# A change to a kernel

A Trainium2 kernel in raw Bass. Each change is traced through the code before it is run; then its result is given, and at the end why.

## The inputs

From the reference program:

~~~python
kernel_name = 'mk_decoder_postln_d1_seqx_r4_838ca9'
~~~

The reference program's inputs, by name, type and shape:

~~~text
x: float32 [2, 512, 1024]
ctx_4096: float32 [2, 1024, 1024]
L0_attn_in_proj_w: float32 [1024, 4096]
L0_attn_conv_w: float32 [2048, 4]
L0_attn_conv_b: float32 [2048]
L0_attn_x_proj_w: float32 [96, 2048]
L0_attn_dt_proj_w: float32 [2048, 64]
L0_attn_dt_bias: float32 [2048]
L0_attn_A_log: float32 [2048, 16]
L0_attn_D_param: float32 [2048]
L0_attn_out_proj_w: float32 [1024, 2048]
L0_attn_dt_ln_w: float32 [64]
L0_attn_B_ln_w: float32 [16]
L0_attn_C_ln_w: float32 [16]
L0_xattn_Wq: float32 [1536, 1024]
L0_xattn_Wk: float32 [384, 1024]
L0_xattn_Wv: float32 [384, 1024]
L0_xattn_Wo: float32 [1024, 1536]
L0_ffn_w1: float32 [3584, 1024]
L0_ffn_w1_scale: float32 [28, 8]
L0_ffn_w3: float32 [3584, 1024]
L0_ffn_w3_scale: float32 [28, 8]
L0_ffn_w2: float32 [1024, 3584]
L0_ffn_w2_scale: float32 [8, 28]
~~~

## The kernel

This version passes the check below. Parts that the changes do not touch are left out, as marked.

~~~python
from collections import namedtuple
from collections import namedtuple
from contextlib import ExitStack
import numpy as np
import concourse.bass as bass
from concourse import mybir
F32 = mybir.dt.float32
F32R = mybir.dt.float32r
ALU = mybir.AluOpType
ACT = mybir.ActivationFunctionType
AX_X = mybir.AxisListType.X
P = 128
B, L, H = 2, 512, 1024
TOK = B * L
HT = H // P
DIN, NS, R, KC = 2048, 16, 64, 4
IT = DIN // P
# ... lines 18 to 22 left out
S = CTX + L
# ... lines 24 to 28 left out
BASE = 16640
TOP = 229344
LINE = 512
class Phase:
# ... lines 33 to 36 left out
    def sem(self, name):
        self.sems.append(self.nc.alloc_semaphore(name))
        return self.sems[-1]
    def release(self):
        left = sorted(s.num for s in self.sems)
        while left:
            n = 1
            while n < len(left) and left[n] == left[0] + n:
                n += 1
            self.nc.sync.sem_clear(range(left[0], left[0] + n))
            left = left[n:]
# ... lines 48 to 50 left out
class Arena:
    def __init__(self, nc, phase, at=BASE):
        self.nc, self.phase, self.at = nc, phase, at
    def __call__(self, name, shape, dt=F32):
        size = 4
        for n in shape[1:]:
            size *= n
        size = (size + 31) // 32 * 32
        assert self.at + size <= TOP, (self.phase, name, self.at + size - TOP)
        t = self.nc.alloc_sbuf_tensor_at(f"{self.phase}_{name}", list(shape), dt, offset=self.at)
        self.at += size
        return t
    def align(self):
        self.at += (BASE - self.at) % LINE
        return self
def f32(ap):
    return ap.bitcast(F32)
def three_passes(nc, out, w_hi, w_lo, x_hi, x_lo, start, stop):
# ... lines 69 to 76 stand in the diff
        def sem(n):
            return res.sem("step_" + n)
        self.nc, self.d = nc, d
        last = Arena(nc, "step", TOP - 4 * B * IT * L + 4 * 4 * 2 * L)
        self.a_hi, self.a_lo = ([last(f"{n}{s}", [P, L], F32R) for s in range(2)] for n in ("a_hi", "a_lo"))
        self.a, self.gate = ([last(f"{n}{s}", [P, L]) for s in range(2)] for n in ("a", "gate"))
        w0, w_hi0, w_lo0 = last("w0", [P, H]), last("w_hi0", [P, H], F32R), last("w_lo0", [P, H], F32R)
        self.w = [w0, last("w1", [P, H])]
        assert last.at <= TOP - 4 * B * IT * L + 4 * 4 * 2 * L + 4 * HT * TOK
        self.rest = last
        low = Arena(nc, "step", TOP - 4 * B * IT * L)
        self.wraw = [low("wraw0", [P, HT, KV * HD])]
        self.w_hi = [w_hi0, low("w_hi1", [P, H], F32R)]
        assert low.at <= TOP - 4 * B * IT * L + 4 * 4 * 2 * L
# ... lines 91 to 96 left out
    def load(self, sp, n):
# ... lines 98 to 101 left out
        sp.dma_start(self.gate[s][:], self.d["z"][IT + n]).then_inc(self.a_ld[s], 16)
        sp.dma_start(self.w[s][:], self.d["w_out"][n]).then_inc(self.w_ld[s], 16)
    def silu(self, act, n):
        s = n % 2
        act.wait_ge(self.a_ld[s], 32 * (n // 2 + 1))
        self.nc.scalar.activation(self.gate[s][:], self.gate[s][:], ACT.Silu).then_inc(self.silu_done, 1)
    def product(self, pool, n):
        s = n % 2
        pool.wait_ge(self.silu_done, n + 1)
        self.nc.gpsimd.tensor_tensor(self.a[s][:], self.a[s][:], self.gate[s][:], ALU.mult).then_inc(self.gated, 1)
# ... lines 112 to 125 left out
class FirstLoads:
    FROM, KT, KH = 112 * 1024, NH * HD // P, NH * HD // P // 2
    HEAD = B * NH - 6
    def __init__(self, nc, res):
        at = Arena(nc, "first", BASE + self.FROM)
        self.wo = at("wo", [P, self.KH, P])
        at = Arena(nc, "first", BASE + self.FROM + 4 * 2 * TOK)
        self.a = at("a", [P, self.KT, L])
        assert at.at <= BASE + self.FROM + 4 * HT * TOK
        at = Arena(nc, "first", BASE + self.FROM - 4 * self.KH * P)
# ... lines 136 to 141 left out
def mamba_in(nc, res, d, ps_all, scan):
    def at(k):
        return Arena(nc, "in", BASE + 1024 * k)
    def sem(n):
        return res.sem("in_" + n)
    NX = B * IT
    NF = 2 * B
    NT = NX + NF
    NG = NX // 2
    BG = NG // B
    FIRST_GROUP = IT + 2
    NW, NX3 = 3, 3
    xc = nc.alloc_sbuf_tensor_at("xc", [P, NX, L], F32, offset=TOP - 4 * NX * L)
# ... lines 155 to 160 left out
    acc = [mid(f"acc{s}", [P, L]) for s in range(2)]
    xc_hi = [mid(f"xc_hi{s}", [P, L], F32R) for s in range(NX3)]
    xc_lo = [mid(f"xc_lo{s}", [P, L], F32R) for s in range(NX3)]
    ssm, sq, rms = (mid(n, [E, L]) for n in ("ssm", "sq", "rms"))
    dtr = mid("dtr", [R + 1, L])
    cw, cb = mid("cw", [P, IT, KC]), mid("cb", [P, IT])
# ... lines 167 to 190 stand in the diff
    main_done, conv_step, left = sem("main_done"), sem("conv_step"), sem("left")
    xc_done, xc_hi_done, xc_lo_done, xc_lo_pool = sem("xc_done"), sem("xc_hi_done"), sem("xc_lo_done"), sem("xc_lo_pool")
    xpw_hi_done, xpw_done, xproj_done = sem("xpw_hi_done"), sem("xpw_done"), sem("xproj_done")
    ssm_done, sq_done, ms_done = sem("ssm_done"), sem("sq_done"), sem("ms_done")
    rms_done, rr_done, n_done, bc_done = sem("rms_done"), sem("rr_done"), sem("n_done"), sem("bc_done")
    dt_mm, abs_done, e_done, l_done = sem("dt_mm"), sem("abs_done"), sem("e_done"), sem("l_done")
    t_done, c_done, r_done, dt_done, u_done = sem("t_done"), sem("c_done"), sem("r_done"), sem("dt_done"), sem("u_done")
    ps_t = ps_all[:, 2:4]
    IN_PSUM = BG
    BY_POOL = range(IT, NX - 2)
    def uses(i):
        return sum(place[n] == place[i] for n in range(i + 1))
    def last_use(i):
        return max((n for n in range(i) if place[n] == place[i]), default=None)
    def stored(eng, i):
        eng.wait_ge(dt_st[place[i]], 16 * uses(i))
    def slot(n):
# ... lines 208 to 213 stand in the diff
                sp.wait_ge(main_done, n - NW + 1 if n < NT - 1 else NX + 2)
            sp.dma_start(w[slot(n)][:], d["w_in"][w_tile(n)]).then_inc(w_ld[slot(n)], 16)
        def load_x(b, k):
# ... lines 217 to 223 stand in the diff
        def store_bc(b):
            sp.wait_ge(bc_done, b + 1)
            sp.dma_start(d["bc"][b], bcn).then_inc(bc_st, 16)
# ... lines 227 to 235 stand in the diff
        load_w(1)
        sp.dma_start(cw[:], d["conv_w"]).then_inc(conv_ld, 16)
        sp.dma_start(cb[:], d["conv_b"]).then_inc(conv_ld, 16)
        load_w(2)
# ... lines 240 to 245 left out
        scan.load_parameters(sp)
        for n in range(NX):
            if n + NW < NT - 1:
                load_w(n + NW)
            if n < HT:
                load_x(1, n)
            group, step = divmod(n - FIRST_GROUP, 4)
            i = 2 * group
            if group >= 0 and step == 3:
# ... lines 255 to 310 stand in the diff
                act.wait_ge(main_done, n - NW + 1 if n < NT - 1 else NX + 2)
            act.wait_ge(w_ld[slot(n)], 16 * (n // NW + 1 + (n == NT - 1)))
            nc.scalar.activation(w_hi[slot(n)][:], w[slot(n)][:], ACT.Copy).then_inc(w_hi_done, 1)
# ... lines 314 to 316 left out
        def silu(n):
            act.wait_ge(conv_step, KC * (n + 1))
            nc.scalar.activation(xc[:, n], acc[n % 2][:], ACT.Silu).then_inc(xc_done, 1)
        def round_xc(n):
            act.wait_ge(xc_done, n + 1)
            if n >= NX3:
                act.wait_ge(xproj_done, n - NX3 + 1)
            nc.scalar.activation(xc_hi[n % NX3][:], xc[:, n], ACT.Copy).then_inc(xc_hi_done, 1)
        def squares(b):
            act.wait_ge(xproj_done, IT * (b + 1))
            if b:
                act.wait_ge(bc_done, b)
                act.wait_ge(bc_st, 16 * b)
# ... lines 330 to 334 left out
        def exponentials(i):
            act.wait_ge(dt_mm, i + 1)
            if i < 2:
                act.wait_ge(main_done, IT)
            else:
                act.wait_ge(c_done, i - 1)
                act.wait_ge(l_done, i - 1)
            nc.scalar.activation(ee[i % 2][:], ps_x[i], ACT.Abs).then_inc(abs_done, 1)
            act.wait_ge(abs_done, i + 1)
            nc.scalar.activation(ee[i % 2][:], ee[i % 2][:], ACT.Exp, scale=-1.0).then_inc(e_done, 1)
        def logarithm(i):
            act.wait_ge(e_done, i + 1)
            if i >= IN_PSUM + 2:
                act.wait_ge(r_done, i - 1)
            elif i >= 2:
                act.wait_ge(dt_done, i - 1)
            nc.scalar.activation(ll[i % 2][:], ee[i % 2][:], ACT.Ln, bias=1.0).then_inc(l_done, 1)
# ... lines 352 to 356 left out
        for n in range(NX):
# ... lines 358 to 362 left out
            if group >= 0 and step == 0:
                for i in range(2):
                    logarithm(2 * group + i)
# ... lines 366 to 376 left out
            if group >= 0 and step == 0:
                for i in range(2):
                    exponentials(2 * group + i)
        gate(act, 0)
        round_w(NX + 2)
        squares(1)
# ... lines 383 to 404 stand in the diff
            dve.wait_ge(main_done, n + 1)
            if n >= 2:
                dve.wait_ge(xc_done, n - 1)
            nc.vector.tensor_scalar(at[:], main_bank[n], cw[:, m, KC - 1:KC], cb[:, m:m + 1],
                                    ALU.mult, ALU.add).then_inc(conv_step, 1)
            for s in range(1, KC):
                dve.wait_ge(conv_step, KC * n + s)
                nc.vector.scalar_tensor_tensor(at[:, s:], main_bank[n][:, :L - s], cw[:, m, KC - 1 - s:KC - s], at[:, s:],
                                               ALU.mult, ALU.add).then_inc(conv_step, 1)
        def rest_xc(n):
            dve.wait_ge(xc_hi_done, n + 1)
            nc.vector.tensor_tensor(xc_lo[n % NX3][:], xc[:, n], f32(xc_hi[n % NX3][:]),
# ... lines 417 to 420 left out
        def normalize(b):
# ... lines 422 to 425 left out
            if b:
                dve.wait_ge(dt_mm, BG)
            nc.vector.scalar_tensor_tensor(dtr[0:R], ssm[0:R], lnw[0:R, 0:1], sq[0:R], ALU.mult, ALU.mult).then_inc(n_done, 1)
            nc.vector.scalar_tensor_tensor(bcn, bcn, lnw[R:E, 0:1], sq[R:E], ALU.mult, ALU.mult).then_inc(bc_done, 1)
        def remainder(i):
            dve.wait_ge(e_done, i + 1)
            if i >= IN_PSUM:
                dve.wait_ge(dt_done, i)
                nc.vector.tensor_scalar(ps_t, ee[i % 2][:], 1.0, -1.0, ALU.add, ALU.add).then_inc(t_done, 1)
                dve.wait_ge(t_done, i + 1)
                nc.vector.tensor_tensor(ps_t, ee[i % 2][:], ps_t, ALU.subtract).then_inc(c_done, 1)
                return
            place_free(i)
            nc.vector.tensor_scalar(dd[i][:], ee[i % 2][:], 1.0, -1.0, ALU.add, ALU.add).then_inc(t_done, 1)
            dve.wait_ge(t_done, i + 1)
            nc.vector.tensor_tensor(dd[i][:], ee[i % 2][:], dd[i][:], ALU.subtract).then_inc(c_done, 1)
        def place_free(i):
# ... lines 443 to 450 stand in the diff
                place_free(i)
            r = dd[i] if i >= IN_PSUM else ll[i % 2]
            nc.vector.scalar_tensor_tensor(r[:], ps_x[i], 0.0, ll[i % 2][:], ALU.max, ALU.add).then_inc(r_done, 1)
        def total(i):
            dve.wait_ge(r_done, i + 1)
            dve.wait_ge(c_done, i + 1)
            c = ps_t if i >= IN_PSUM else ll[i % 2][:]
            nc.vector.tensor_tensor(dd[i][:], dd[i][:], c, ALU.add).then_inc(dt_done, 1)
# ... lines 459 to 465 left out
        for n in range(NX):
# ... lines 467 to 481 left out
            if i == BG - 2:
# ... lines 483 to 494 left out
        remainder(BG - 2)
        ramp(BG - 2)
        normalize(1)
        remainder(BG - 1)
        ramp(BG - 1)
        for i in range(BG - 2, BG):
            total(i)
        for i in range(IN_PSUM, NG):
# ... lines 503 to 505 left out
    def gpsimd(pool):
# ... lines 507 to 509 left out
        def rest_xc(n):
            pool.wait_ge(xc_hi_done, n + 1)
            nc.gpsimd.tensor_tensor(xc_lo[n % NX3][:], xc[:, n], f32(xc_hi[n % NX3][:]),
# ... lines 513 to 522 stand in the diff
            rest_w(n + 2)
            group, step = divmod(n - FIRST_GROUP, 4)
            if n < NX and group >= 0 and step == 3:
                product(2 * group)
            if n < NX and group > 0 and step == 0:
                product(2 * group - 1)
# ... lines 529 to 538 stand in the diff
    def main(pe, n, between=None, at=0):
        b = n // IT if n < NX else B - 1
        if n == 0:
            pe.wait_ge(w_lo_first, 1)
        else:
# ... lines 544 to 549 stand in the diff
            if n % IT == 0 and n < NX:
                pe.wait_ge(x_lo_done[b], k + 1)
            if between is not None and k == at:
                between()
# ... lines 554 to 561 stand in the diff
            if n in BY_POOL:
                pe.wait_ge(xc_lo_pool, n - IT + 1)
            else:
                pe.wait_ge(xc_lo_done, n + 1 if n < IT else n + 1 - len(BY_POOL))
            pe.wait_ge(xpw_done, 1)
            three_passes(nc, ps_xp[b], xpw_hi[:, m], xpw_lo[:, m], xc_hi[n % NX3][:], xc_lo[n % NX3][:],
                         m == 0, m == IT - 1).then_inc(xproj_done, 1)
# ... lines 569 to 572 left out
        def dt_product(i):
            b = i // BG
# ... lines 575 to 577 left out
            if b and i < BG + 2:
                pe.wait_ge(rms_done, B)
                pe.wait_ge(ssm_done, B)
                pe.wait_ge(r_done, BG - 1)
            elif b:
                if i == BG + 2:
# ... lines 584 to 589 stand in the diff
                last = nc.tensor.matmul(ps_x[i][:, n], dtw[:, 2 * i % IT + n], dtr[:], start=True, stop=True)
            last.then_inc(dt_mm, 1)
        def products(group):
            for i in range(2):
                dt_product(2 * group + i)
        for n in range(NX):
# ... lines 596 to 598 left out
            if n == IT + 1:
                main(pe, n, lambda: mean_squares(0), 2)
            elif n == FIRST_GROUP:
                main(pe, n, lambda: products(0), 4)
            else:
                main(pe, n)
# ... lines 605 to 608 left out
            elif n >= 2:
                xproj(n - 2)
        main(pe, NX)
        xproj(NX - 2)
        xproj(NX - 1)
        main(pe, NX + 1, lambda: mean_squares(1), 2)
        for i in range(BG, BG + 2):
# ... lines 616 to 623 stand in the diff
    NIT = B * IT
    CG = 4
    CW = P // CG
# ... lines 627 to 631 left out
    KW = KV * HD
# ... lines 633 to 653 left out
    assert slot <= NSUM
# ... lines 655 to 659 left out
    def at(k):
        return Arena(nc, "scan", BASE + 1024 * k)
    late = TOP - 4 * B * IT * L
    wk, wv = at(0)("wk", [P, HT, KW]), at(12)("wv", [P, HT, KW])
    cx = [at(24)("cx0", [P, HT, TOKS]), Arena(nc, "scan", at(112).at + 64)("cx1", [P, HT, TOKS])]
    ya = at(0)("ya", [P, IT, L])
    zs = Arena(nc, "scan", at(112).at + 64)("zs", [P, GN, L])
# ... lines 667 to 674 left out
    dbx_at = Arena(nc, "scan", at(96).at + 64)
    dbx = [dbx_at(f"dbx{s}", [P, 2 * L]) for s in range(SL)]
    par = Arena(nc, "scan", late - 6 * 1024)
# ... lines 678 to 681 left out
    assert par.at <= late and small.at <= at(72).at
    last = Arena(nc, "scan", late)
# ... lines 684 to 687 left out
    ps_a = [ps_all[:, m:m + 2].rearrange("p n l -> p (n l)") for m in (0, 6, 4)]
    ps_y, ps_x = ps_all[:, 2], ps_all[:, 3]
# ... lines 690 to 700 left out
    wk_ld, k_mm, kb_done = sem("wk_ld"), sem("k_mm"), sem("kb_done")
# ... lines 702 to 711 left out
    z_st = [sem(f"z_st{s}") for s in range(2)]
# ... lines 713 to 715 left out
    EARLY = 3
# ... lines 717 to 724 left out
    def load_spread(sp, tile, src, done):
        for a in range(CG):
            sp.dma_start(tile[a * CW:(a + 1) * CW], src.rearrange("(c d) l -> d c l", c=CG)).then_inc(done, 16)
    def load_rows(sp, b):
        for tile, row, done in ((b_bc[b], 0, b_ld[b]), (c_bc[b], NS, c_ld[b])):
            for a in range(CG):
                r = row + NB * a
                sp.dma_start(tile[a * CW:(a + 1) * CW], d["bc"][b, r:r + NB].partition_broadcast(CW)).then_inc(done, 16)
    def load_parameters(sp):
        sp.dma_start(a_exp[:], d["a_log"]).then_inc(par_ld, 16)
# ... lines 735 to 740 stand in the diff
        load_spread(sp, u[it % 2], d["u"][it], u_ld[it % 2])
    def load_xs(sp, it):
        sp.dma_start(xs[it % 2][:], d["xc"][it]).then_inc(xs_ld[it % 2], 16)
    def load_chunk(eng, c):
        eng.dma_start(cx[c % 2][:], d["ctx"][c // 2][:, :, (c % 2) * TOKS:(c % 2 + 1) * TOKS]).then_inc(cx_ld[c % 2], 16)
    def load_wz(eng, q):
        eng.dma_start(wz[q % ZC][:], d["w_in"][IT + gate_tile(q)[1]]).then_inc(wz_ld[q % ZC], 16)
    def load_wc(eng, m):
        eng.dma_start(wc[m % 2][:], d["w_out_t"][m]).then_inc(wc_ld[m % 2], 16)
    def product(pool, n):
        it, k = divmod(n, NK)
# ... lines 752 to 758 left out
        nc.gpsimd.tensor_tensor(dbx[n % SL][:].rearrange("p (h l) -> p h l", h=2), u[it % 2][:, c:c + 2],
                                b_bc[b][:, k // 2].unsqueeze(1).to_broadcast([P, 2, L]),
                                ALU.mult).then_inc(dbx_ready, 1)
    def sync(sp, before, free_early):
        def store(it):
            sp.wait_ge(epi_done, it + 1)
            sp.dma_start(d["y"][it], yb[it % 2][:]).then_inc(y_st[it % 2], 16)
        def load_gated(g):
# ... lines 767 to 782 stand in the diff
                    load_wz(sp, q)
            if it == 4:
                free_early()
                load_rows(sp, 1)
            if it + 2 < NIT:
                sp.wait_ge(a_ready, 3 * NK * (it + 1))
                load_dt(sp, it + 2)
                sp.wait_ge(dbx_ready, NK * (it + 1))
                load_u(sp, it + 2)
                sp.wait_ge(xs_done, it + 1)
                load_xs(sp, it + 2)
# ... lines 794 to 811 left out
        for s in range(2):
# ... lines 813 to 815 left out
            sp.wait_ge(z_st[s], 16 * (NZ + HT) // 2)
    def scalar(act, before):
# ... lines 818 to 835 left out
        def store_z(i, of):
            act.wait_ge(z_st[i % 2], 16 * (i // 2))
            nc.scalar.activation(zb[i % 2][:], ps_x, ACT.Copy).then_inc(zb_done, 1)
            act.wait_ge(zb_done, i + 1)
            act.dma_start(of, zb[i % 2][:]).then_inc(z_st[i % 2], 16)
# ... lines 841 to 851 left out
        def load_gates(g):
            if g:
                act.wait_ge(ya_done, GN * g)
            for i in range(2):
                act.wait_ge(z_st[i], 16 * GN * (g + 1) // 2)
            act.dma_start(zs[:], d["z"][GN * g:GN * (g + 1)].rearrange("i p l -> p i l")).then_inc(zs_ld, 16)
        def silu(g):
# ... lines 859 to 864 stand in the diff
        copy_out = {"z": copy_gate, "k": store_keys, "v": store_values, "o": copy_out_product}
        def free_a(n):
# ... lines 867 to 876 left out
        for n in range(NP):
            it, k = divmod(n, NK)
            if k == 0:
# ... lines 880 to 887 stand in the diff
                    load_chunk(act, q // KF + 2)
            group, step = divmod(n - GATE_FIRST, GATE_EVERY)
# ... lines 890 to 898 left out
            else:
                act.wait_ge(before.r_done, IT - 2 + n)
# ... lines 901 to 915 left out
    def vector(dve):
        def times_c(n):
# ... lines 918 to 920 left out
            nc.vector.tensor_tensor(g[n % SG][:].rearrange("p (h l) -> p h l", h=2),
                                    ps_a[n % SA].rearrange("p (h l) -> p h l", h=2),
                                    c_bc[n // (NP // B)][:, n % NK // 2].unsqueeze(1).to_broadcast([P, 2, L]),
                                    ALU.mult).then_inc(g_ready, 1)
        for n in range(NP):
# ... lines 926 to 930 left out
            nc.vector.tensor_tensor_scan(out[:], ps_a[n % SA], dbx[n % SL][:], 0.0, ALU.mult, ALU.add).then_inc(scanned, 1)
# ... lines 932 to 938 left out
    def gpsimd(pool):
        def times_c(n):
# ... lines 941 to 944 left out
            nc.gpsimd.tensor_tensor(v, v, c_bc[b][:, n % NK // 2].unsqueeze(1).to_broadcast([P, 2, L]),
                                    ALU.mult).then_inc(g_pool, 1)
        def gate(i):
            pool.wait_ge(ya_ld[i // GN], 16)
            pool.wait_ge(zs_done, i // GN + 1)
            nc.gpsimd.tensor_tensor(ya[:, i], ya[:, i], zs[:, i % GN], ALU.mult).then_inc(ya_done, 1)
        for n in range(NP):
            if n >= EARLY:
                product(pool, n)
# ... lines 954 to 956 left out
            if 0 <= group < IT // GN and 0 < step - GATE_EVERY // 2 <= GN:
                gate(GN * group + step - GATE_EVERY // 2 - 1)
        for n in range(steps.AHEAD):
            steps.product(pool, n)
    def tensor(pe, before):
# ... lines 962 to 966 left out
        def free_x(kind, q):
            done = {o: sum(unit[0] == o and end < ENDS[kind, q] for unit, end in ENDS.items()) for o in "kvzo"}
            if done["z"] + done["o"]:
                pe.wait_ge(zb_done, done["z"] + done["o"])
            if done["k"]:
                pe.wait_ge(kb_done, done["k"])
            if done["v"]:
                pe.wait_ge(vb_done, done["v"])
        def key_unit(q, ks):
            c, i = divmod(q, KF)
            if i == 0:
                pe.wait_ge(wk_ld, 16)
                pe.wait_ge(cx_ld[c % 2], 16 * (c // 2 + 1))
            for k in ks:
                last = nc.tensor.matmul(ps_x[:, 0:TOKS], wk[:, k, i * P:(i + 1) * P], cx[c % 2][:, k], start=k == 0, stop=k == HT - 1)
# ... lines 982 to 999 left out
                last = nc.tensor.matmul(ps_x, wc[m % 2][:, k], ya[:, k], start=k == 0, stop=k == IT - 1)
            return last, o_mm
# ... lines 1002 to 1008 stand in the diff
                if it:
                    pe.wait_ge(epi_done, it)
# ... lines 1011 to 1022 left out
            if t in UNITS:
                kind, q, ks = UNITS[t]
                if ks[0] == 0:
                    free_x(kind, q)
# ... lines 1027 to 1033 stand in the diff
    early = Phase(nc)
    first = mamba_in(nc, early, d, ps_all, scan)
    with nc.Block() as block:
        @block.sync
        def _(sp):
            first.sync(sp)
            scan.sync(sp, first, early.release)
        @block.scalar
        def _(act):
            first.scalar(act)
            scan.scalar(act, first)
        @block.vector
        def _(dve):
            first.vector(dve)
            scan.vector(dve)
        @block.gpsimd
        def _(pool):
            first.gpsimd(pool)
            scan.gpsimd(pool)
        @block.tensor
        def _(pe):
            first.tensor(pe)
            scan.tensor(pe, first)
class Norm:
    def __init__(self, nc, res, phase, v, mean_w, eps, sq, std, rstd, ps_mean, ps_var, summed=False, shared=0, like=None, squares_of=None):
        def sem(n):
            return res.sem(f"{phase}_ln_{n}")
# ... lines 1061 to 1073 left out
        self.out_done, self.out_pool, self.stored = sem("out_done"), sem("out_pool"), sem("stored")
# ... lines 1075 to 1112 left out
    def variance(self, pe):
# ... lines 1114 to 1121 left out
        elif self.summed:
# ... lines 1123 to 1155 left out
    def scale_tile(self, dve, m):
        self.nc.vector.tensor_tensor(self.tile(m), self.tile(m), self.rstd[:], ALU.mult).then_inc(self.out_done, 1)
# ... lines 1158 to 1161 left out
    def pool(self, pool):
        pool.wait_ge(self.rstd_done, 1)
        pool.wait_ge(self.c_done, HT)
        for m in range(self.by_vector, HT):
            self.nc.gpsimd.tensor_tensor(self.tile(m), self.tile(m), self.rstd[:], ALU.mult).then_inc(self.out_pool, 1)
    def wait_tile(self, eng, m):
        if m < self.by_vector:
            eng.wait_ge(self.out_done, m + 1)
        else:
            eng.wait_ge(self.out_pool, m - self.by_vector + 1)
    def sync(self, sp, out):
        for m in range(HT):
            self.wait_tile(sp, m)
            sp.dma_start(out(m), self.v[:, m]).then_inc(self.stored, 16)
    def wait_stored(self, sp):
        sp.wait_ge(self.stored, 16 * HT)
FeedForward = namedtuple("FeedForward", "sync scalar vector gpsimd tensor")
Queries = namedtuple("Queries", "sync scalar vector gpsimd tensor banks_free")
Heads = namedtuple("Heads", """sync scalar vector gpsimd tensor load_first set_first round_first split_first row reduce_max
                               maximum transposes last_store all_stored scores_done exponentials_done remainders_done
                               values_done last_reciprocals last_divide divided""")
def project_norm_qkv(nc, res, d, ps, heads, steps):
    sb = Arena(nc, "mid")
    def sem(n):
        return res.sem("mid_" + n)
    KT = IT
    NSTEP = KT
    KW = KV * HD
# ... lines 1190 to 1212 left out
    sb.at = high
# ... lines 1214 to 1249 left out
    def sync(sp):
# ... lines 1251 to 1260 left out
        for n in range(NSTEP):
            if n >= steps.AHEAD:
                steps.load(sp, n)
            if n in RAW_AT:
                b, i = divmod(RAW_AT.index(n), 2)
                c = slice(HT // 2 * i, HT // 2 * (i + 1))
                sp.dma_start(wraw[b][:, c], d[("w_k", "w_v")[b]][:, c]).then_inc(wraw_ld[b][i], 16)
# ... lines 1268 to 1357 left out
    def vector(dve):
# ... lines 1359 to 1393 left out
        def keys(b):
            dve.wait_ge(rstd_done, b + 1)
            for i in range(KF):
# ... lines 1397 to 1399 left out
                nc.vector.tensor_tensor(kb[i][:], rstd[b][:], ps_k[:, i], ALU.mult).then_inc(kb_done, 1)
# ... lines 1401 to 1403 left out
        def query(m):
            if m >= 2:
                dve.wait_ge(q_st[m % 2], 16 * (m // 2))
            for b in range(B):
                dve.wait_ge(q_mm, B * m + b + 1)
                nc.vector.tensor_tensor(qb[m % 2][:, b], rstd[b][:], ps_q[:, m % 2, b], ALU.mult).then_inc(qb_done, 1)
# ... lines 1410 to 1447 left out
    def gpsimd(pool):
# ... lines 1449 to 1454 left out
        def scale(b):
# ... lines 1456 to 1458 left out
            for m in range(HT):
                nc.gpsimd.tensor_tensor(one(b, m), one(b, m), rstd[b][:], ALU.mult).then_inc(x1_done, 1)
# ... lines 1461 to 1555 left out
def attention(nc, res, d, ps, attn, ahead):
    def sem(n):
        return res.sem("at_" + n)
# ... lines 1559 to 1565 left out
    early = Arena(nc, "at", BASE + 4 * HT * TOK)
# ... lines 1567 to 1573 left out
    low = Arena(nc, "at")
# ... lines 1575 to 1580 left out
    on = [early(f"on{s}", [HD, L]) for s in range(2)]
# ... lines 1582 to 1617 left out
    def last_store(sp):
        store(sp, NHD - 1)
# ... lines 1620 to 1622 left out
    def scores_done(eng):
        eng.wait_ge(s_mm, ST * NHD)
    def exponentials_done(eng):
        eng.wait_ge(exp_done, ST * NHD)
    def remainders_done(eng):
        eng.wait_ge(p_lo_done, ST * NHD)
    def values_done(eng):
        eng.wait_ge(pv_mm, ST * NHD)
    def divided(eng):
        eng.wait_ge(on_done, 3 * NHD)
# ... lines 1633 to 1739 left out
    def divide(dve, hd):
# ... lines 1741 to 1743 left out
        for c in range(0, HD, NB1):
            nc.vector.tensor_tensor(on[hd % 2][c:c + NB1], ps_o[hd % 2][c:c + NB1], rs[HD:P], ALU.mult).then_inc(on_done, 1)
# ... lines 1746 to 1848 left out
def heads_and_feed_forward(nc, res, d, steps, carried, attn, out, ahead):
    ps = res.bank("heads_ps", [P, 8, L])[:]
    heads, forward = attention(nc, res, d, ps, attn, ahead), None
    early = Phase(nc)
# ... lines 1853 to 1881 left out
def attention_out_feed_forward(nc, res, d, ps, heads, attn, out, ahead):
# ... lines 1883 to 1885 left out
    HK = HT // 2
    NJ = FT // 2
    NM = 7
    NW, NX = 8, 4
    sb = Arena(nc, "ff")
    def sem(n):
        return res.sem("ff_" + n)
# ... lines 1893 to 1958 left out
    at = {hq: n for n, hq in enumerate(order)}
# ... lines 1960 to 1975 left out
    def left(h, q):
# ... lines 1977 to 2134 left out
    def scalar(act):
# ... lines 2136 to 2149 left out
        def round_x(q, wait, ks=range(HK)):
# ... lines 2151 to 2158 left out
        def round_w(n):
# ... lines 2160 to 2170 left out
            nc.scalar.activation(w_hi[n % NW][:], left(h, q), ACT.Copy).then_inc(w_hi_done, 1)
# ... lines 2172 to 2177 left out
        def silu(h, q, i, ready, done):
# ... lines 2179 to 2187 left out
            nc.scalar.activation(hb[i][:], bank(h, q), ACT.Silu).then_inc(done, 1)
# ... lines 2189 to 2302 left out
    def vector(dve):
# ... lines 2304 to 2339 left out
        def rest_w(n):
            h, q = order[n]
            dve.wait_ge(w_hi_done, n + 1)
            nc.vector.tensor_tensor(w_lo[n % NW][:], left(h, q), f32(w_hi[n % NW][:]), ALU.subtract).then_inc(w_lo_done, 1)
# ... lines 2344 to 2368 left out
        def product(h, q, i, silu_done, ready, done):
            dve.wait_ge(silu_done, h // 2 + 1)
            dve.wait_ge(ready, h + 1)
            nc.vector.tensor_tensor(hb[i][:], hb[i][:], bank(h, q), ALU.mult).then_inc(done, 1)
# ... lines 2373 to 2562 left out
        for m in range(HT):
            t = y_tile(m, 0)[:, halves[1]]
            nc.vector.tensor_tensor(t, t, rstd2[0][:, halves[1]], ALU.mult).then_inc(out_done[0], 1)
    def gpsimd(pool):
        def scale_w(h):
# ... lines 2568 to 2570 left out
            for i in range(4):
# ... lines 2572 to 2574 left out
                nc.gpsimd.tensor_tensor(r, r, c, ALU.mult).then_inc(ws_done, 1)
        def scale_w2(j):
# ... lines 2577 to 2579 left out
            nc.gpsimd.tensor_tensor(r, r, c, ALU.mult).then_inc(w2s_done, 1)
# ... lines 2581 to 2591 left out
        def add_u(m, b, done):
            t = y_tile(m, b)
            nc.gpsimd.tensor_tensor(t, t, v[m % HK][:], ALU.add).then_inc(done, 1)
# ... lines 2595 to 2643 left out
        for m in range(HT):
            nc.gpsimd.tensor_tensor(y_tile(m, 1), y_tile(m, 1), rstd2[1][:], ALU.mult).then_inc(out_done[1], 1)
        pool.wait_ge(rstd_done[0], 1)
        pool.wait_ge(sq_done[0], HT)
        for m in range(HT):
            t = y_tile(m, 0)[:, halves[0]]
            nc.gpsimd.tensor_tensor(t, t, rstd2[0][:, halves[0]], ALU.mult).then_inc(out_pool, 1)
    def tensor(pe):
# ... lines 2652 to 2660 left out
        def bank_free(n):
# ... lines 2662 to 2671 left out
            else:
                done = {1: (sg22_done, h22_done), 3: (sg12_done, h12_done), 5: (sg11_done, h11_done),
                        6: (sg21_done, h21_done)}[q][h % 2]
                pe.wait_ge(done, h // 2 + 1)
        def product(n):
# ... lines 2677 to 2715 left out
        for n in range(ND - NX):
            r, k = divmod(n, NJ)
            if k == 0 and r >= 2:
                done, count = ((du_done, HK), (y12_done, HK), (du_done, 2 * HK), (y12_done, 3 * HK), (du_done, 3 * HK))[r - 2]
                pe.wait_ge(done, count)
# ... lines 2721 to 2815 left out
~~~

## The check

Each version is built for the chip and then run in the instruction-level simulator with its race detector on. The run must end, and the outputs must be finite and agree with the reference within bounds. A version can fail by a data race, a semaphore race, a deadlock, NaN or inf, wrong values, a read of memory that it has not written, or a refusal by the build. The simulator fills memory that was never written with NaN and refuses most reads of bytes that still belong to an earlier tile.

## Change 1, to the kernel above

~~~diff
--- before.py
+++ after.py
@@ -69,8 +69,8 @@
     nc.tensor.matmul(out, w_hi, x_hi, start=start, stop=False)
     nc.tensor.matmul(out, w_hi, x_lo, start=False, stop=False)
     return nc.tensor.matmul(out, w_lo, x_hi, start=False, stop=stop)
-Projection = namedtuple("Projection", "sync scalar vector gpsimd tensor r_done dt_done last_store last_gate last_main")
-Scan = namedtuple("Scan", "sync scalar vector gpsimd tensor load_parameters load_rows load_dt load_u load_xs product early")
+Projection = namedtuple("Projection", "sync scalar vector gpsimd tensor r_done dt_done late_stores late_stored")
+Scan = namedtuple("Scan", "sync scalar vector gpsimd tensor load_parameters load_rows load_dt load_u load_xs load_wk product early")
 class OutputSteps:
     AHEAD, ROUNDED = 2, 1
     def __init__(self, nc, res, d):
@@ -167,24 +167,25 @@
     lnw, eps, meanw = mid("lnw", [E, 1]), mid("eps", [E, 1]), mid("meanw", [E, E])
     assert mid.at <= at(121).at
     xpw, xpw_lo, xpw_hi = at(121)("xpw", [P, IT, E]), at(121)("xpw_lo", [P, IT, E], F32R), at(127)("xpw_hi", [P, IT, E], F32R)
-    low = at(0)
-    ee, ll, uu, places = ([low(f"{n}{s}", [P, 2, L]) for s in range(2)] for n in ("ee", "ll", "uu", "dd"))
-    assert low.at <= at(32).at
-    places += [at(133)("dd2", [P, 2, L]), at(114)("dd3", [P, 2, L])]
-    place = [i % 3 if i % 3 < 2 or i < BG else 3 for i in range(NG)]
+    ee, ll = ([at(k + 4 * s)(f"{n}{s}", [P, 2, L]) for s in range(2)] for n, k in (("ee", 12), ("ll", 20)))
+    uu = [xc[:, 2 * i:2 * i + 2] for i in range(NG)]
+    places = [at(28)("dd0", [P, 2, L]), at(114)("dd1", [P, 2, L]), Arena(nc, "in", at(108).at + 64)("dd2", [P, 2, L]),
+              at(133)("dd3", [P, 2, L]), at(0)("dd4", [P, 2, L])]
+    place = [0, 3, 4, 0, 3, 4, 0, 4, 0, 1, 2, 0, 1, 2, 0, 1]
     dd = [places[n] for n in place]
-    zf = [t[:] for t in acc] + [at(100)("zf2", [P, L])[:], nc.alloc_sbuf_tensor_at("in_zf3", [P, L], F32, offset=TOP - 4 * NX * L + 4 * 8 * L)[:]]
+    zf = [t[:] for t in acc] + [at(100 + 2 * s)(f"zf{s}", [P, L])[:] for s in range(2)]
     bcn = ssm[R:E]
-    main_bank = [ps_all[:, n % 2] for n in range(NT - 1)] + [ps_all[:, 3]]
+    main_bank = [ps_all[:, n % 2] for n in range(NT - 1)] + [ps_all[:, 0]]
     ps_xp, ps_ms = [ps_all[0:E, 6], ps_all[0:E, 7]], [ps_all[0:E, 4], ps_all[0:E, 6]]
     ps_x = [ps_all[:, (4, 2)[i % 2]:(4, 2)[i % 2] + 2] for i in range(BG)]
     ps_x += [ps_all[:, m:m + 2] for m in (6, 4, 0, 6, 4, 0, 6, 4)]
     x_ld = [[sem(f"x_ld{b}_{k}") for k in range(HT)] for b in range(B)]
     w_ld = [sem(f"w_ld{s}") for s in range(NW)]
     conv_ld, par_ld, dtw_ld = sem("conv_ld"), sem("par_ld"), sem("dtw_ld")
-    z_st, xc_st, xc_first, bc_st = sem("z_st"), sem("xc_st"), sem("xc_first"), sem("bc_st")
+    z_st, bc_st = sem("z_st"), sem("bc_st")
+    xc_st = [sem(f"xc_st{s}") for s in range(4)]
     dt_st = [sem(f"dt_st{s}") for s in range(len(places))]
-    u_st = [sem(f"u_st{s}") for s in range(2)]
+    u_first, u_st, u_late = sem("u_first"), sem("u_st"), sem("u_late")
     x_hi_done, x_lo_done = [sem(f"x_hi_done{b}") for b in range(B)], [sem(f"x_lo_done{b}") for b in range(B)]
     w_hi_done, w_lo_first, w_lo_done = sem("w_hi_done"), sem("w_lo_first"), sem("w_lo_done")
     eps_set, one_set = sem("eps_set"), sem("one_set")
@@ -208,6 +209,9 @@
         return n % NW if n < NT - 1 else 0
     def w_tile(n):
         return n % IT if n < NX else IT + n - NX
+    def store_u(sp, i, done):
+        sp.wait_ge(u_done, i + 1)
+        sp.dma_start(d["u"][2 * i:2 * i + 2].rearrange("i p l -> p i l"), uu[i]).then_inc(done, 16)
     def sync(sp):
         def load_w(n):
             if n >= NW:
@@ -217,7 +221,9 @@
             sp.dma_start(x[b][:, k], d["x_t"][k, :, b * L:(b + 1) * L]).then_inc(x_ld[b][k], 16)
         def store_conv(n):
             sp.wait_ge(xc_done, n + 1)
-            sp.dma_start(d["xc"][n], xc[:, n]).then_inc(xc_st if n else xc_first, 16)
+            if n >= 4:
+                sp.wait_ge(xc_st[n % 4], 16 * (n // 4))
+            sp.dma_start(d["xc"][n], xc[:, n]).then_inc(xc_st[n % 4], 16)
         def store_gate(m):
             sp.wait_ge(left, m + 1)
             sp.dma_start(d["z"][IT + m], zf[m]).then_inc(z_st, 16)
@@ -227,9 +233,6 @@
         def store_dt(i):
             sp.wait_ge(dt_done, i + 1)
             sp.dma_start(d["dt"][2 * i:2 * i + 2].rearrange("i p l -> p i l"), dd[i][:]).then_inc(dt_st[place[i]], 16)
-        def store_u(i):
-            sp.wait_ge(u_done, i + 1)
-            sp.dma_start(d["u"][2 * i:2 * i + 2].rearrange("i p l -> p i l"), uu[i % 2][:]).then_inc(u_st[i % 2], 16)
         load_w(0)
         for k in range(HT):
             load_x(0, k)
@@ -255,56 +258,62 @@
                 store_dt(i)
             if group > 0 and step == 0:
                 store_dt(i - 1)
-                store_u(i - 2)
+                store_u(sp, i - 2, u_st if i > 2 else u_first)
             if group > 0 and step == 1:
-                store_u(i - 1)
+                store_u(sp, i - 1, u_st)
             if n == IT + 1:
                 store_bc(0)
             if n:
                 store_conv(n - 1)
             if n == 4:
-                sp.wait_ge(xc_first, 16)
+                sp.wait_ge(xc_st[0], 16)
                 scan.load_xs(sp, 0)
-        load_w(NT - 1)
         store_conv(NX - 1)
         sp.wait_ge(xproj_done, NX)
         sp.wait_ge(bc_st, 16)
-        stored(sp, BG - 3)
+        stored(sp, BG - 4)
+        sp.wait_ge(u_done, BG - 3)
         scan.load_rows(sp, 0)
-        store_dt(BG - 2)
-        store_dt(BG - 1)
-        for m in range(2):
-            store_gate(m)
+        store_gate(0)
+        load_w(NT - 1)
+        store_gate(1)
+        store_bc(1)
         for i in range(BG - 2, BG):
-            store_u(i)
-        store_bc(1)
-        for i in range(BG, NG):
             store_dt(i)
-            if i == BG + 1:
-                store_gate(2)
-            store_u(i)
-        for s in range(2):
-            sp.wait_ge(u_st[s], 16 * NG // 2)
+            store_u(sp, i, u_st)
+        store_dt(BG)
+        sp.wait_ge(u_first, 16)
+        sp.wait_ge(main_done, NT - 1)
+        scan.load_dt(sp, 0)
+        store_gate(2)
+        store_dt(BG + 1)
+        scan.load_u(sp, 0)
+        store_dt(BG + 2)
+        stored(sp, BG - 1)
+        scan.load_wk(sp)
+        for i in range(BG + 3, BG + 5):
+            store_dt(i)
+        store_gate(3)
+        sp.wait_ge(main_done, NT)
+        scan.load_dt(sp, 1)
+        for i in range(BG + 5, NG):
+            store_dt(i)
+        scan.load_u(sp, 1)
         for i in range(NG - 3, NG):
             stored(sp, i)
-        sp.wait_ge(xc_st, 16 * (NX - 1))
+        for s in range(4):
+            sp.wait_ge(xc_st[s], 16 * NX // 4)
+        sp.wait_ge(u_st, 16 * (BG - 1))
         sp.wait_ge(bc_st, 16 * B)
-        sp.wait_ge(z_st, 16 * (NF - 1))
-    def last_store(sp):
-        sp.wait_ge(left, NF)
-        sp.dma_start(d["z"][IT + NF - 1], zf[NF - 1]).then_inc(z_st, 16)
-        sp.wait_ge(main_done, NT)
-        sp.wait_ge(dt_mm, NG)
-        scan.load_dt(sp, 1)
-        scan.load_u(sp, 1)
         sp.wait_ge(z_st, 16 * NF)
+    def late_stores(sp):
+        for i in (BG + 4, BG + 5, BG, BG + 1, BG + 2, BG + 3, BG + 6, BG + 7):
+            store_u(sp, i, u_late)
+    def late_stored(eng):
+        eng.wait_ge(u_late, 16 * BG)
     def gate(act, m):
         act.wait_ge(main_done, NX + m + 1)
         nc.scalar.activation(zf[m], main_bank[NX + m], ACT.Copy).then_inc(left, 1)
-    def last_gate(act):
-        act.wait_ge(u_done, 5)
-        act.wait_ge(xc_st, 16 * (NX - 1))
-        gate(act, NF - 1)
     def scalar(act):
         def round_w(n):
             if n >= NW:
@@ -383,22 +392,16 @@
         root(1)
         gate(act, 1)
         for i in range(BG, NG, 2):
-            for n in range(2):
-                exponentials(i + n)
-            for n in range(2):
-                logarithm(i + n)
-                if i == BG and n == 0:
-                    gate(act, 2)
-            if i == BG + 2:
+            exponentials(i)
+            if i == BG + 4:
+                gate(act, 3)
+            exponentials(i + 1)
+            logarithm(i)
+            if i == BG:
+                gate(act, 2)
+            logarithm(i + 1)
+            if i == BG:
                 round_w(NT - 1)
-            if i == BG + 4:
-                act.wait_ge(dt_st[0], 16)
-                act.wait_ge(dt_st[1], 16)
-                for s in range(2):
-                    act.wait_ge(u_st[s], 16)
-                act.wait_ge(main_done, NT - 1)
-                scan.load_dt(act, 0)
-                scan.load_u(act, 0)
     def vector(dve):
         def conv(n):
             at, m = acc[n % 2], n % IT
@@ -443,8 +446,11 @@
             if last_use(i) is not None:
                 stored(dve, last_use(i))
                 dve.wait_ge(u_done, last_use(i) + 1)
-            elif place[i] == 3:
+            elif place[i] == 1:
                 dve.wait_ge(bc_done, B)
+            elif place[i] == 2:
+                dve.wait_ge(bc_st, 16 * B)
+                dve.wait_ge(xproj_done, NX)
         def ramp(i):
             dve.wait_ge(l_done, i + 1)
             if i >= IN_PSUM:
@@ -513,10 +519,9 @@
                                     ALU.subtract).then_inc(xc_lo_pool, 1)
         def product(i):
             pool.wait_ge(dt_done, i + 1)
-            pool.wait_ge(xc_done, 2 * i + 2)
-            if i >= 2:
-                pool.wait_ge(u_st[i % 2], 16 * (i // 2))
-            nc.gpsimd.tensor_tensor(uu[i % 2][:], dd[i][:], xc[:, 2 * i:2 * i + 2], ALU.mult).then_inc(u_done, 1)
+            for n in range(2 * i, 2 * i + 2):
+                pool.wait_ge(xc_st[n % 4], 16 * (n // 4 + 1))
+            nc.gpsimd.tensor_tensor(uu[i], dd[i][:], uu[i], ALU.mult).then_inc(u_done, 1)
         for n in range(1, 3):
             rest_w(n)
         for n in range(1, NX + 1):
@@ -529,10 +534,13 @@
             if n in BY_POOL:
                 rest_xc(n)
         for i in range(BG - 2, NG):
-            if i == BG + 4:
+            if i == BG:
                 rest_w(NT - 1)
             if i == NG - 1:
-                pool.wait_ge(z_st, 16 * (NF - 1))
+                pool.wait_ge(z_st, 16 * NF)
+                pool.wait_ge(u_st, 16 * (BG - 1))
+                stored(pool, BG + 5)
+                pool.wait_ge(u_done, BG + 6)
                 for n in range(scan.early):
                     scan.product(pool, n)
             product(i)
@@ -544,6 +552,8 @@
             pe.wait_ge(w_lo_done, n)
         if n >= NX + 2:
             pe.wait_ge(left, n - NX - 1)
+            if n == NT - 1:
+                pe.wait_ge(r_done, BG + 3)
         elif n >= 2:
             pe.wait_ge(conv_step, KC * (n - 1))
         for k in range(HT):
@@ -554,8 +564,6 @@
             last = three_passes(nc, main_bank[n], w_hi[slot(n)][:, k], w_lo[slot(n)][:, k], x_hi[b][:, k], x_lo[b][:, k],
                                 k == 0, k == HT - 1)
         last.then_inc(main_done, 1)
-    def last_main(pe):
-        main(pe, NT - 1)
     def tensor(pe):
         def xproj(n):
             b, m = divmod(n, IT)
@@ -584,6 +592,8 @@
                     pe.wait_ge(left, NF - 1)
                 else:
                     pe.wait_ge(r_done, i - 2)
+                if i == BG + 5:
+                    pe.wait_ge(left, NF)
             elif i >= 2:
                 pe.wait_ge(r_done, i - 1)
             for n in range(2):
@@ -616,8 +626,10 @@
             dt_product(i)
         main(pe, NX + 2)
         for i in range(BG + 2, NG):
+            if i == BG + 5:
+                main(pe, NT - 1)
             dt_product(i)
-    return Projection(sync, scalar, vector, gpsimd, tensor, r_done, dt_done, last_store, last_gate, last_main)
+    return Projection(sync, scalar, vector, gpsimd, tensor, r_done, dt_done, late_stores, late_stored)
 def mamba_scan(nc, res, d, ps_all, steps):
     def sem(n):
         return res.sem("scan_" + n)
@@ -735,6 +747,8 @@
         sp.dma_start(d_p[:], d["d_param"]).then_inc(par_ld, 16)
         sp.dma_start(ident[:], d["ident"]).then_inc(par_ld, 16)
         sp.dma_start(sel[:], d["sel"]).then_inc(par_ld, 16)
+    def load_wk(sp):
+        sp.dma_start(wk[:], d["w_k"]).then_inc(wk_ld, 16)
     def load_dt(sp, it):
         load_spread(sp, dt[it % 2], d["dt"][it], dt_ld[it % 2])
     def load_u(sp, it):
@@ -767,16 +781,16 @@
             c = slice(GN * g, GN * (g + 1))
             sp.dma_start(ya[:, c], d["y"][c].rearrange("i p l -> p i l")).then_inc(ya_ld[g], 16)
         sp.wait_ge(before.dt_done, IT)
-        sp.dma_start(wk[:], d["w_k"]).then_inc(wk_ld, 16)
         load_chunk(sp, 0)
+        load_xs(sp, 1)
         sp.dma_start(wv[:], d["w_v"]).then_inc(wv_ld, 16)
         load_chunk(sp, 1)
-        before.last_store(sp)
-        load_xs(sp, 1)
+        before.late_stores(sp)
         for it in range(NIT):
             if it:
                 store(it - 1)
             if it == 1:
+                before.late_stored(sp)
                 for k in range(HT):
                     sp.dma_start(x[:, k], d["x_t"][k]).then_inc(x_ld, 16)
                 for q in range(ZC):
@@ -859,6 +873,8 @@
             act.wait_ge(zs_ld, 16 * (g + 1))
             nc.scalar.activation(zs[:], zs[:], ACT.Silu).then_inc(zs_done, 1)
         def after(it):
+            if it == 0:
+                before.late_stored(act)
             act.wait_ge(summed, CG * NB * (it + 1))
             act.wait_ge(y_st[it % 2], 16 * (it // 2))
             nc.scalar.activation(yb[it % 2][:], ps_y, ACT.Copy).then_inc(epi_done, 1)
@@ -880,8 +896,6 @@
                 act.wait_ge(dt_ld[it % 2], 16 * CG * (it // 2 + 1))
             if k == 3 and it:
                 after(it - 1)
-            if n == 4:
-                before.last_gate(act)
             for kind, q in drains(n):
                 copy_out[kind](q)
                 if kind == "k" and q % KF == KF - 1 and q // KF + 2 < NCH:
@@ -1002,7 +1016,6 @@
         units = {"k": key_unit, "v": value_unit, "z": gate_unit, "o": out_unit}
         pe.wait_ge(par_ld, 16 * 4)
         pe.wait_ge(before.dt_done, IT)
-        before.last_main(pe)
         for t in range(NSUM):
             it, m = divmod(t, NB)
             if m == 0:
@@ -1027,7 +1040,7 @@
                 last, done = units[kind](q, ks)
                 if t == ENDS[kind, q]:
                     last.then_inc(done, 1)
-    return Scan(sync, scalar, vector, gpsimd, tensor, load_parameters, load_rows, load_dt, load_u, load_xs, product, EARLY)
+    return Scan(sync, scalar, vector, gpsimd, tensor, load_parameters, load_rows, load_dt, load_u, load_xs, load_wk, product, EARLY)
 def mamba(nc, res, d, steps):
     ps_all = res.bank("mamba_ps", [P, 8, L])[:]
     scan = mamba_scan(nc, res, d, ps_all, steps)
~~~

### Trace

1. Hunks in order.
 - The Projection and Scan tuples gain `late_stores`, `late_stored` and `load_wk`, and drop `last_*`.
 - `ee` moves to 12..20 KiB and `ll` to 20..28. `uu` becomes views of `xc`. There are five `dd` places and a new `place` list. `zf2`/`zf3` sit at 100 and 102. The last gate tile uses PSUM bank 0.
 - Semaphores: `xc_st` in four, plus `u_first`, `u_st` and `u_late`.
 - `store_u` is hoisted, and `store_conv` waits per slot.
 - The tail of `sync` is reordered, with u stores 8..15 moved to `late_stores`.
 - The ACT tail now holds `gate(3)`, and the loads leave ACT.
 - `place_free` has new cases, `product` works in place, and the pool tail has new waits.
 - PE runs `main(NT-1)` before dt product 13.
 - Scan: wk loads early, `load_xs(1)` moves, `late_stored` guards x and `yb`.

2. Constants: IT=16, NX=32, NF=4, NT=36, NG=16, BG=8, FIRST_GROUP=18. Places by i: 0:0, 1:3, 2:4, 3:0, 4:3, 5:4, 6:0, 7:4, 8:0, 9:1, 10:2, 11:0, 12:1, 13:2, 14:0, 15:1.

3. In-place u. `product(i)` overwrites `xc[:, 2i:2i+2]`. Could the DRAM store, `round_xc` or `rest_xc` still be reading? The store is covered by `pool.wait_ge(xc_st[n % 4], 16 * (n // 4 + 1))`: for i=0 it needs 16 on slots 0 and 1, for i=5 it needs 48 on slots 2 and 3 (n=10, 11), for i=15 it needs 128 on slots 2 and 3. Slot increments are serialised by the wait in `store_conv`. The rounding reads precede `xproj_done`, then normalisation, `dt_mm` and `dt_done`. Closed.

4. Counts of u stores. Group 1 step 0 has i=2 and stores u 0 on `u_first`. Stores 1..7 use `u_st`, seven in all, so `16 * (BG - 1)` = 112 is exact. `late_stores` has eight entries, which matches 128.

5. PSUM bank 0. `main(34)` uses it and `gate(2)` drains it. dt product 10 takes banks 0 and 1 after `left` 3. `main(35)` waits for `r_done` 11, which is ramp 10. dt product 13 needs bank 0 again and waits for `left` 4, after `gate(3)`. ACT issues `exponentials(12)`, then `gate(3)`, then `exponentials(13)`, and PE issues dt 12, main 35, dt 13. No cycle and no bank conflict.

6. Weight for tile 35. `load_w(35)` waits for `main_done` 34, the end of tile 33, the last user of slot 0. `w_ld[0]` must reach 16*(11+1+1)=208: twelve loads for n=0..33 plus this one is thirteen. Pool's `rest_w(35)` stands before product 8, while ACT's `round_w(35)` follows `logarithm(9)`, which needs only `dt_done` 8. Totals 6 and 7 need no product later than 7. No cycle.

7. `place_free`. Ramp 8 reuses place 0 after store 6 and `u_done` 7, ramp 9 waits for `bc_done` 2, ramp 10 waits for `bc_st` 32 and `xproj_done` 32, ramp 11 waits for store 8 and `u_done` 9. SP issues `store_bc(1)` and `store_dt(8)` before any wait that depends on these. Ramp 15 waits through last use 12, so `dt_done` 16 implies only `u_done` 13.

8. wk at 0 overlaps dd4. `stored(sp, BG - 1)` covers store 7, and `store_u(sp, 7, u_st)` has waited for `u_done` 8, so product 7 has read it. Closed by those two lines.

9. Loading dt 0 from DRAM needs store 0. DVE awaited that store before place 0 was reused at i=3, and SP has since seen `dt_done` 9. u 0 and u 1 are covered by `u_first`. The exact SBUF places of scan's dt and u are left out, so nothing is concluded about them.

10. Early products write dbx 0..2 from 96 KiB+64. `zf2`/`zf3` at 100..104 overlap them, and `pool.wait_ge(z_st, 16 * NF)` requires all four gate stores. Closed.

11. Removed waits on SP. The old tail had `sp.wait_ge(u_st[s], 16 * NG // 2)`, so every u store, hence every product, had finished before the scan loads. The new tail waits for dt stores 13..15, `xc_st`, `u_st` 112, `bc_st` and `z_st`. The highest `u_done` SP waits for directly is 8. The scan's SP code then runs `sp.wait_ge(before.dt_done, IT)`, `load_chunk(sp, 0)`, `load_xs(sp, 1)`, the wv load and `load_chunk(sp, 1)`; only after them come `before.late_stores(sp)` and its `u_done` waits.

12. Do those loads touch bytes a product still reads? `cx1` starts at 112 KiB+64 and dd1 at 114 KiB, 4 KiB long. `cx1` is `[P, HT, TOKS]` with HT=8, 32*TOKS bytes, so it passes 114 KiB once TOKS is at least 63. TOKS is not printed, but it is a token chunk, and 128 would give 4 KiB. dd1 is `dd[15]`, read by `nc.gpsimd.tensor_tensor(uu[i], dd[i][:], uu[i], ALU.mult)` at i=15. That instruction starts only after `dt_done` 16 and follows the three early products on the pool queue.

13. Does anything order product 15 before the chunk load? `dt_done` 16 is a DVE increment and starts the product; it does not end it. `stored` for 15 is a DMA that reads the same dd1, a sibling reader of the product. By step 7, `dt_done` 16 carries `u_done` 13 at most. `load_chunk` is a bare `dma_start`. `z_st` and `u_st` are signalled by DMAs independent of product 15. So the DMA write of `cx1` and pool's read of dd1 are unordered.

14. The same gap may exist for `cx0` at 24 KiB against dd0 at 28..32, read by product 14, if TOKS exceeds 128. wv at 12 overlaps `ee` and `ll`, whose readers end by `dt_done` 16; that one is ordered.

15. `after(0)` and the x loads wait for `late_stored`, so late u stores from xc are protected there.

16. Ranking: no deadlock was found, and counts and banks agree. The unordered pair of steps 12 and 13 exists on every schedule as a missing edge, so a race detector should report it. Timing might hide it in values, but not in ordering. The forecast is a data race between the `cx1` load (and perhaps `cx0`) and the last products on gpsimd.

Verdict before the run: it fails with a data race (chance of passing: 17 in 100).

### Result

The version failed with a data race.

~~~text
RaceCondition: Single-core race (core 0)
WRITE(scan_cx0_67) without proper synchronization with prior op READ(in_dd0_150) which is Pool instruction #69, but this WRITE is only synchronized with Pool instructions through #67. The current op is SDMA packets on HWDGE queue of SP (qSPDynamicHW) engines 0,1,2,3,4,5,6,7,8,9,10,11,12,13,14,15 (#152 on engine 0).
Prior Instruction I-5205 :  PL TensorTensor wait:S[in_xc_st1]>=128 out=[dt.float32@xc_109_set+14336:[[16384, 128], [1, 1024]]] in=[dt.float32@in_dd0_150_set:[[1024, 128], [1, 1024]], dt.float32@xc_109_set+14336:[[16384, 128], [1, 1024]]] op=AluOpType.mult  update:S[in_u_done]++1
Current Instruction I-455 :  SP DMACopy wait:S[in_dt_done]>=16 out=[dt.float32@scan_cx0_67_set:[[2048, 128], [256, 8], [1, 256]]] in=[dt.float32@in_ctx_set:[[512, 1024], [1, 1], [1, 256]]] queue=qSPDynamicHW mode=Copy oob_is_err=True cce_op=AluOpType.bypass single_packet=False ant_dge_precooked=False  update:S[scan_cx_ld0]+=16
~~~

## Trying a fix

Steps 12 to 14 found this fault. The message names the `cx0` case of step 14: the DMA view of 8 by 256 floats makes TOKS 256, so `scan_cx0_67` fills 24 to 32 KiB over `in_dd0_150`, which product 14, Pool #69, reads. The repair must supply `u_done` 15, and 16 for `cx1`.

~~~diff
--- before.py
+++ after.py
@@ -307,4 +307,5 @@
         sp.wait_ge(bc_st, 16 * B)
         sp.wait_ge(z_st, 16 * NF)
+        sp.wait_ge(u_done, NG)
     def late_stores(sp):
         for i in (BG + 4, BG + 5, BG, BG + 1, BG + 2, BG + 3, BG + 6, BG + 7):
~~~

SP now holds `u_done` 16 before either chunk load, so the last reads of dd0 and dd1 have ended. Product 15 needs the early scan products, whose rows and u loads SP issues before the new wait, and all dt and gate stores are issued before it too, so no cycle is seen. The late u stores stay behind the chunk loads. The remaining risk is a second race, hidden so far, over the scan tiles in left-out lines, such as dt 1 or xs 1. Chance of passing: 81 in 100.

The patched version passed the check.

The pass bears out that the last products and the chunk loads were the unordered pair; the patched version was not run on a chip. The wait cures the fault but orders more than needed: chunk 0 needs only `u_done` 15, yet it now also waits for product 15, as do `load_xs(sp, 1)` and the wv load. The place of `xs[1]` is in left-out lines, so whether that load needs the wait is not shown. No run tested the `cx1` pair alone. The forecast's second race was a guess at left-out lines and did not show.

## Why change 1 failed

A DMA that overwrites a buffer must be ordered after the completion of every earlier compute reader on another engine, by a wait of its own or through other waits; this rests on the code and the message. The kernel before had it in `sp.wait_ge(u_st[s], 16 * NG // 2)`, because each of those stores was issued after its own `u_done` wait. The change moved u stores 8 to 15 behind the chunk loads. Without the wait a chip could read context data as dt (not run).

The trace in hindsight. Steps 11 to 14 decided it. The trace led with `cx1` against `dd1`; the reported pair was `cx0` against `dd0`, which step 14 held only as "may exist". TOKS, which is not printed as a constant, is above both of the trace's thresholds, so both overlaps are real. The `cx1` pair was not seen to fail, and the patched version orders it as well.

Step 11 is false in "every u store, hence every product, had finished before the scan loads": the old ACT code issued `scan.load_dt(act, 0)` at `i == BG + 4`, and `load_rows` ran earlier still. It holds for the chunk loads.

To carry over. When stores are deferred past later loads, list every completion that their waits also proved. Order each load that reuses a buffer after all of its readers, directly or through a wait that implies their completion. The producer's semaphore or a sibling store's does not by itself prove that a compute reader has ended.
